# A change to a kernel

A Trainium2 kernel in raw Bass. Each change is traced through the code before it is run; then its result is given, and at the end why.

## The inputs

The reference program's inputs, by name, type and shape:

~~~text
x: float32 [4, 256, 256]
ctx_512: float32 [4, 256, 64]
L0_xattn_W0: float32 [8, 64, 32]
L0_xattn_a_self0: float32 [8, 32]
L0_xattn_a_neigh0: float32 [8, 32]
L0_xattn_b0: float32 [8, 32]
L0_xattn_W1: float32 [8, 256, 32]
L0_xattn_a_self1: float32 [8, 32]
L0_xattn_a_neigh1: float32 [8, 32]
L0_xattn_b1: float32 [8, 32]
L0_ffn_w_router: float32 [256, 8]
L0_ffn_w_gate: float32 [8, 256, 512]
L0_ffn_w_up: float32 [8, 256, 512]
L0_ffn_w_down: float32 [8, 512, 256]
L1_xattn_Wq: float32 [64, 64]
L1_xattn_Wk: float32 [64, 64]
L1_xattn_gamma_raw: float32 []
L1_ffn_ln1_w: float32 [256]
L1_ffn_ln2_w: float32 [256]
L1_ffn_Wq: float32 [256, 4096]
L1_ffn_Wk: float32 [256, 512]
L1_ffn_Wv: float32 [256, 512]
L1_ffn_Wo: float32 [4096, 256]
L1_ffn_Wr: float32 [256, 32]
L1_ffn_expert_bias: float32 [32]
L1_ffn_Wg: float32 [32, 256, 128]
L1_ffn_Wu: float32 [32, 256, 128]
L1_ffn_Wd: float32 [32, 128, 256]
L1_ffn_Wsg: float32 [256, 128]
L1_ffn_Wsu: float32 [256, 128]
L1_ffn_Wsd: float32 [128, 256]
~~~

## The kernel

This version passes the check below. Parts that the changes do not touch are left out, as marked.

~~~python
from contextlib import ExitStack
import numpy as np
import concourse.bass as bass
from concourse import mybir
P = 128
B, N, D = 4, 256, 256
T = B * N // P
NT = N // P
HC = D // P
FC = 64
GH, GO = 8, 32
E0, I0, K0 = 8, 512, 2
E1, I1, K1 = 32, 128, 8
TOPK = int(N * 0.3)
NH, KV, HD = 32, 4, 128
REP = NH // KV
EPS = 1e-5
MASK = 1e10
NEG = 0.2
ROW = 32
# ... lines 21 to 27 stand in the diff
GU = HC * I0
WROW = 3 * GU
ROUND = float(2 ** 23)
LEAD = 6
F32 = mybir.dt.float32
F32R = mybir.dt.float32r
BF16 = mybir.dt.bfloat16
I32 = mybir.dt.int32
ALU = mybir.AluOpType
ACT = mybir.ActivationFunctionType
X = mybir.AxisListType.X
def split_product(pe, out, lhs, rhs, first, last):
    pe.matmul(out, lhs[0], rhs[0], start=first, stop=False)
    pe.matmul(out, lhs[0], rhs[1], start=False, stop=False)
    return pe.matmul(out, lhs[1], rhs[0], start=False, stop=last)
def bcast(ap, where, count):
    return ap.unsqueeze(where).to_broadcast(
        list(ap.shape[:where]) + [count] + list(ap.shape[where:]))
class Chain:
    def __init__(self, eng, sem):
        self.eng, self.sem, self.n = eng, sem, 0
    def link(self, ins):
        self.n += 1
        ins.then_inc(self.sem, 1)
        self.eng.wait_ge(self.sem, self.n)
    def restart(self):
        self.eng.sem_clear(self.sem)
        self.n = 0
EARLY = ((0, 0), (1, 0), (2, 0), (0, 1), (1, 1), (2, 1), (3, 0), (3, 1))
# ... lines 57 to 66 left out
def build(nc, x, ctxT, W0, W1, a_self0, a_neigh0, a_self1, a_neigh1, b01,
          w_router, w_gate, w_up, w_down, WqT, WkT, gamma, ln1, ln2, Wq, Wk, Wv, Wo, Wr, ebias,
          Wg, Wu, Wd, ident_in, ind_in, rope_q, rope_k, causal_in, before_in, out):
    with ExitStack() as ctx:
# ... lines 71 to 74 left out
        bank = [ctx.enter_context(nc.psum_tensor(f"bank{i}", [P, 512], F32)) for i in range(8)]
# ... lines 76 to 92 left out
        rq = sb("rq", [P, 2, N])
# ... lines 94 to 98 left out
        work = sb("work", [P, N])
        top8 = sb("top8", [P, 8])
        gam = sb("gam", [P, 4])
        route = sb("route", [P, 6, T, E1])
        rcol = sb("rcol", [P, 4, T])
        padded = sb("padded", [P, T, 16])
        kept = sb("kept", [P, T, 16])
        rtop = sb("rtop", [P, T, 8])
        wt1 = sb("wt1", [P, E1 + 1, T])
        wr0 = sb("wr0", [P, HC, E0])
        wr1 = sb("wr1", [P, HC, E1])
        eb = sb("eb", [P, E1])
        sig = kv[:].rearrange("p j n -> p (j n)").rearrange("p (t n) -> p t n", t=T)
        kT = kv[:, 0, :]
        vt = kv[:, 1, :].rearrange("p (t n) -> p t n", t=T)
        flat = lambda a: a[:].rearrange("p a n -> p (a n)")
        adj = flat(norm).rearrange("p (a u n) -> p a u n", a=B, u=NT)
        h1T = flat(actT).rearrange("p (a c n) -> p a c n", a=B, c=HC)
        feat = (rq, rk)
        avec1 = flat(kv)[:, 0:2 * D].rearrange("p (a n) -> p a n", a=2)
        wa_tmp1 = flat(kv)[:, 2 * D:6 * D].rearrange("p (a n) -> p a n", a=4)
        hgT = flat(norm)[:, 0:2 * I0].rearrange("p (a c n) -> p a c n", a=2, c=I0 // P)
        x1T = route[:].rearrange("p a t e -> p (a t e)")[:, 0:2 * HC * N].rearrange("p (a c n) -> p a c n", a=2, c=HC)
        early = ctx.enter_context(ExitStack())
        def sb_early(name, shape, dt=F32):
            return early.enter_context(nc.sbuf_tensor(name, shape, dt))
        first_use = early.enter_context(ExitStack())
        avec = first_use.enter_context(nc.sbuf_tensor("avec", [P, 2, D], F32))
# ... lines 127 to 138 stand in the diff
        bT = sb_early("bT", [P, 2, HC])
        bT1 = sb_early("bT1", [P, 2, HC])
        wst0 = sb_early("wst0", [FC, TR])
        wst1 = sb_early("wst1", [P, HC, TR])
        ind = sb_early("ind", [TR, GH, P + PAD], F32R)
        st_parts = sb_early("st_parts", [TR, 2, N], F32R)
        edge_min = sb_early("edge_min", [P, RING, 2])
        neg_rstd = sb_early("neg_rstd", [P, T])
        row_sum = sb_early("row_sum", [P, 2, NT, QUAD])
        g_out = sb_early("g_out", [P, 2, N])
        g_exp = sb_early("g_exp", [P, N])
        g_pos = sb_early("g_pos", [P, 2, N])
        w_all = sb_early("w_all", [P, E0, 3, GU])
        early.close()
        wq_g = sb("wq_g", [P, HC, REP * HD])
        wk_g = sb("wk_g", [P, HC, HD])
        wv_g = sb("wv_g", [P, HC, HD])
        sparse = ctx.enter_context(ExitStack())
        def sb_sparse(name, shape, dt=F32):
            return sparse.enter_context(nc.sbuf_tensor(name, shape, dt))
        xg = sb_sparse("xg", [P, 3, D])
        xgT = sb_sparse("xgT", [P, 2, HC, P])
        gact = sb_sparse("gact", [P, 2, I0])
        hid = sb_sparse("hid", [P, 2, I0])
        yg = sb_sparse("yg", [P, 3, D])
        sb_sparse("ahead", [P, 2 * HC * (REP + 1) * HD])
        before = sb_sparse("before", [P, P + TILES])
        ones = sb_sparse("ones", [P, P])
# ... lines 167 to 209 left out
        rot_s = sb("rot_s", [P, 2, 512])
        qT = flat(norm).rearrange("p (a n) -> p a n", a=4)
        prob = sb("prob", [P, 4, 3 * P])
        pmin = sb("pmin", [P, 4, 2])
        psum_ = sb("psum_", [P, 4, 2])
        pinv = sb("pinv", [P, 4, 2])
        probT = sb("probT", [P, 2, 3 * P])
        nought = sb("nought", [P, 2 * D], BF16)
        norm2 = sb("norm2", [P, T // 2, D])
        ms = sb("ms", [P, T])
        rms = sb("rms", [P, T])
        wo_g = sb("wo_g", [P, REP, D])
        gate_w = sb("gate_w", [P, 2, HC, I1])
        up_w = sb("up_w", [P, 2, HC, I1])
        down_w = sb("down_w", [P, 2, I1 // P, D])
        x_rows = nc.dram_tensor("x_rows", (TILES * P, D), F32, kind="Internal").ap()
        y_rows = nc.dram_tensor("y_rows", (TILES * P, D), F32, kind="Internal").ap()
        S = {n: sem(n) for n in (
            "x_in", "ident_in", "const_in", "gat_in", "gat1_in", "sim_in", "w_all_in", "before_in",
            "zero_out", "xg_in0", "xg_in1", "xg_in2", "y_out0", "y_out1", "y_out2",
            *(f"tok_in{t}" for t in range(T)),
            "att_in", "wqk_in", "wv_in", "wo_in", "moe_in0", "moe_in1",
            "dve_held", "pe_held", "pool_held", "sp_held",
            "dve_chain", "pool_chain", "act_chain",
            "ctx_in", "ind_in", "x_lead", "x_var", "x_base", "x_rms", "ind_done", "zero_done", "wa_done", "sd_done", "row_zeroed",
            "chosen_done", "earlier_done", "count_ready", "slot_done", "owner_done", "rows_lead", "rows_out",
            "xg_turned", "xgT_copied", "gate_ready", "up_ready", "gact_done", "hid_done",
            "hid_turned", "hgT_copied", "y_ready", "y_copied", "tok_added", "sig_kept", "sig_scaled", "gam_half",
# ... lines 238 to 244 stand in the diff
            "logit_ready", "rexp_done", "rmax_done", "sq_done", "ms_done", "rms_done", "norm2_done", "norm2T_ready", "x3_added",
            "gu1", "silu1", "hid1", "down1", "acc1", "whi1", "wlo1", "hidf1", "hidh1", "actT_hi", "actT_lo",
            "wqk_hi", "wqk_lo", "wo_hi", "wo_lo",
            "q_ready", "q_swapped", "q_taken", "q_sin", "q_rot",
            "s_ready", "s_shift", "p_exp", "p_inv", "p_norm", "pT_ready", "pT_copied",
            "o_ready", "o_high", "o_copied", "o_used", "wo_added", "nought_set",
            "out_done")}
        expert_in = {1: (S["moe_in0"], S["moe_in1"])}
        mix = {
            1: dict(E=E1 + 1, IC=I1 // P, scale=1.0, wt=wt1, gu=S["gu1"], silu=S["silu1"],
                    hid=S["hid1"], down=S["down1"], acc=S["acc1"], whi=S["whi1"], wlo=S["wlo1"],
                    hidf=S["hidf1"], hidh=S["hidh1"], src=(Wg, Wu, Wd)),
        }
        ROUNDS = 2 * B
        UNITS = GH
# ... lines 260 to 271 stand in the diff
            return r if off == 0 and B <= r < ROUNDS else None
        def alphaT_copied(k):
# ... lines 274 to 280 stand in the diff
        AU = BLOCKS * BU
        JOBS = REP + 2
        JOB_AT = (-7, -6, -4, -3, -1, 1, 2, 4, 5, 7)
        FIRST, END = JOB_AT[0], AU + 7
        WQK_PARTS = [slice(0, HD)] + [slice(HD + 2 * HD * p, 3 * HD + 2 * HD * p) for p in range(REP // 2)]
        def placed(s, mod):
            if isinstance(s, int) and s < len(EARLY):
                e, half = EARLY[s]
                if e in (0, 3):
                    return half, (gate_0, up_0, down_0)
                return half, tuple(w[:, e % 2] for w in (gate_r, up_r, down_r))
            return mod % 2, tuple(w[:, mod // 2] for w in (gate_r, up_r, down_r))
        def turn2_bank(t):
            return (Q_BANK[0], Q_BANK[1], bank[1], bank[3])[t // 2][:, t % 2 * D:t % 2 * D + D]
        def logit_bank(half):
            return (Q_BANK[0] if half == 0 else bank[6])[:, 0:T // 2 * E1].rearrange("p (t e) -> p t e", t=T // 2)
        def unit_of(u):
            blk, rem = divmod(u, BU)
            return (blk, blk // 2, blk % 2) + divmod(rem, 2)
        def job_in(k, lag=0):
            n = next((n for n in range(BLOCKS * JOBS) if n // JOBS * BU + JOB_AT[n % JOBS] == k - lag), None)
            return None if n is None else (n, *divmod(n, JOBS))
        def turn_bank(t):
            return (W_BANK[t] if t < 2 else bank[2 + t]) if t < 4 else W_BANK[t % 2]
        def norm_rows(t):
            return norm[:, t, :] if t < 4 else norm_b[:, t - 4, :]
        def turned(blk, i):
            return blk * (REP + 1) + i - 1
        def wqk_part_in(k):
            g, p = divmod(k + 2 * BU - 4, 2 * BU)
            return (g, p // 2) if 1 <= g < KV and p % 2 == 0 and p // 2 < len(WQK_PARTS) else None
        def wo_part_in(k):
            if -6 <= k < REP - 6:
                return (0, (k + 6) // 2) if k % 2 == 0 else None
            g, p = divmod(k + 12, 2 * BU)
# ... lines 316 to 416 left out
        def _(pe):
# ... lines 418 to 431 left out
            def graph_attention():
                FEAT, MISC, ZB, PTB, OB = bank[0], bank[1], bank[2:4], bank[4:6], bank[6:8]
                pe.wait_ge(S["wa_done"], 1)
                pe.wait_ge(S["ctx_in"], 16)
                def sources(r):
                    layer, b = divmod(r, B)
# ... lines 438 to 440 left out
                def prep(r):
                    if r >= B:
                        pe.wait_ge(S["g_elu"], QUADS * (r - B + 1))
# ... lines 444 to 450 left out
                def features(r, nt):
                    if nt == 0 and r >= 1:
                        pe.wait_ge(S["feat_copied"], r)
                    if nt == 0 and r >= B + 3:
                        pe.wait_ge(S["x1_added"], r - B - 2)
                    ks, src = sources(r)
                    for c in range(ks):
                        mm = pe.matmul(FEAT[:, nt * D:nt * D + D], src(c)[:, nt * P:nt * P + P],
                                       w0[:] if r < B else w1[:, c, :], start=c == 0, stop=c == ks - 1)
                    mm.then_inc(S["feat_ready"], 1)
                def edges(k):
                    r, h = divmod(k, UNITS)
                    if k == 0:
                        pe.wait_ge(S["ind_done"], 1)
                    if h == 0:
                        pe.wait_ge(S["st_copied"], 2 * r + 2)
                    if k >= 2:
                        pe.wait_ge(S["z_copied"], k - 1)
                    pe.matmul(ZB[k % 2].rearrange("p (u n) -> p u n", u=NT), ind[:, h, 0:P],
                              bcast(st_parts[:, r % 2, :], 1, NT), start=True, stop=False)
                    for nt in range(NT):
                        mm = pe.matmul(ZB[k % 2][:, nt * N:nt * N + N].rearrange("p (u n) -> p u n", n=PAD),
                                       st_parts[:, r % 2, nt * P:nt * P + P],
                                       bcast(ind[:, h, P:], 1, N // PAD), start=False, stop=nt == NT - 1)
                    mm.then_inc(S["z_ready"], 1)
                def turn(k):
                    pe.wait_ge(S["alpha_done"], k + 1)
                    if k >= 2:
                        pe.wait_ge(*alphaT_copied(k - 2))
                    for mc in range(NT):
                        for nt in range(NT):
# ... lines 482 to 506 stand in the diff
                    if r > B:
                        pe.wait_ge(S["x1_added"], r - B)
                    for nt in range(NT):
                        for c in range(HC):
                            mm = pe.transpose(FEAT[:, nt * D + c * P:nt * D + c * P + P],
                                              x1T[:, r % 2, c, nt * P:nt * P + P], ident[:])
                    mm.then_inc(S["x1_ready"], 1)
                prep(0)
# ... lines 515 to 532 stand in the diff
                    if t < T:
                        pe.wait_ge(S["norm_done"], which * T + t + 1)
                        if which * T + t >= 2:
                            pe.wait_ge(S["normT_copied"], which * T + t - 1)
                        for c in range(HC):
                            mm = pe.transpose(bank[t % 2][:, c * P:c * P + P], norm[:, t, c * P:c * P + P], ident[:])
                        mm.then_inc(S["normT_ready"], 1)
                    if w is not None and t >= 2:
                        E = w.shape[2]
                        pe.wait_ge(S["normT_copied"], which * T + t - 1)
                        for c in range(HC):
                            mm = pe.matmul(bank[2][:, (t - 2) * E:(t - 1) * E], actT[:, c, (t - 2) * P:(t - 1) * P],
                                           w[:, c, :], start=c == 0, stop=c == HC - 1)
                if w is not None:
                    mm.then_inc(S["logit_ready"], 1)
            GB, UB, DB = bank[0:2], bank[2:4], bank[4:8]
            def gate_up(s, mod):
                m = mix[1]
                half, (gw, uw, dw) = placed(s, mod)
                if isinstance(s, int) and s < 6:
                    if s < AHEAD:
                        pe.wait_ge(m["wlo"], 3 * s + 3)
                    if s == 0:
                        pe.wait_ge(S["actT_lo"], 4)
                        pe.wait_ge(S["rexp_done"], 2)
                    if s < 2:
                        pe.wait_ge(S["s_shift"], AU - 1 + s)
                    if s == AHEAD:
                        pe.wait_ge(S["actT_lo"], 5)
# ... lines 562 to 687 left out
            def symmetric():
                pe.wait_ge(S["sig_kept"], T)
                for t in range(T):
                    b, nt = divmod(t, NT)
# ... lines 692 to 704 left out
            def attention():
                def project(n, blk, i):
                    g, half = divmod(blk, 2)
# ... lines 708 to 743 left out
                def turn(u):
                    pe.wait_ge(S["p_norm"], u + 1)
                    if u >= 1:
                        pe.wait_ge(S["pT_copied"], u)
                    for j in range(3):
                        mm = pe.transpose(PT_BANK[:, j * P:j * P + P], prob[:, u % 4, j * P:j * P + P], ident[:])
                    mm.then_inc(S["pT_ready"], 1)
                def weigh(u):
                    blk, g, half, r, b2 = unit_of(u)
                    t = NT * (2 * half + b2)
                    pe.wait_ge(S["pT_copied"], u + 1)
                    if u % BU == 0:
                        pe.wait_ge(S["q_taken"], blk * JOBS + 1)
                    if u >= 1:
                        pe.wait_ge(S["o_copied"], u)
                    pe.matmul(O_BANK[:, 0:N], vt[:, t, :], probT[:, u % 2, 0:N], start=True, stop=False)
                    pe.matmul(O_BANK[:, P:N], vt[:, t + 1, :], probT[:, u % 2, N:N + P],
                              start=False, stop=True).then_inc(S["o_ready"], 1)
# ... lines 762 to 779 left out
                for k in range(FIRST, END):
                    if 0 <= k - 2 < AU:
                        turn(k - 2)
                    if 0 <= k + 1 < AU:
                        scores(k + 1)
                    if (q := job_in(k)) is not None:
# ... lines 786 to 794 left out
                    if 0 <= k - 3 < AU:
                        weigh(k - 3)
# ... lines 797 to 801 left out
            graph_attention()
            pe.wait_ge(S["const_in"], 16 * 5)
            turn_norm(0, wr0)
            rank_slots()
            similarity()
            sparse_mixture()
            symmetric()
            for t in range(2):
                turn_rows_norm(t)
            attention()
            mixture()
        @block.scalar
        def _(act):
            chain = Chain(act, S["act_chain"])
            def roots(src, scale):
                act.activation(sd[:], src, ACT.Sqrt, bias=eps[:, 0:1], scale=scale).then_inc(S["sd_done"], 1)
            def graph_attention():
                FEAT, ZB, PTB = bank[0], bank[2:4], bank[4:6]
                def copy_z(k):
                    act.wait_ge(S["z_ready"], k + 1)
                    if k >= RING:
                        act.wait_ge(S["alphaT_ready"], k - RING + 1)
                    act.activation(alpha[:, k % RING, :], ZB[k % 2][:], ACT.Copy, scale=NEG if k % 2 else 1.0).then_inc(S["z_copied"], 1)
                def copy_features(r):
                    act.wait_ge(S["feat_ready"], NT * (r + 1))
                    act.activation(feat[r % 2].rearrange("p u c -> p (u c)"), FEAT[:], ACT.Copy
                                   ).then_inc(S["feat_copied"], 1)
                def exps(k):
# ... lines 830 to 836 stand in the diff
                                             accum_out=row_sum[:, j % 2, nt, k % QUAD:k % QUAD + 1])
                    ins.then_inc(S["alpha_done"], 1)
                def copy_T(k):
                    act.wait_ge(S["alphaT_ready"], k + 1)
                    j = k // QUAD
                    if j >= 2:
                        act.wait_ge(S["av_done"], j - 1)
                    act.activation(alphaT[:, j % 2, k % QUAD].rearrange("p m n -> p (m n)"), PTB[k % 2][:],
                                   ACT.Copy).then_inc(S["alphaT_act"], 1)
                def exp_out(j):
                    layer, c = j // QUADS // B, j % QUADS
                    act.wait_ge(S["g_norm"], j + 1)
                    if j >= 1:
                        act.wait_ge(S["g_elu"], j)
                    act.activation(g_exp[:], g_out[:, j % 2, :], ACT.Exp, bias=bT[:, layer, c:c + 1]
                                   ).then_inc(S["g_exps"], 1)
                act.wait_ge(S["ind_in"], 16)
                act.activation(ind[:], ind_f[:], ACT.Copy).then_inc(S["ind_done"], 1)
                copy_features(0)
# ... lines 856 to 868 stand in the diff
                act.wait_ge(expert_in[1][par], e * 24 + (48 - 24 * par))
                if isinstance(e, int) and e == 0:
                    act.wait_ge(S["q_ready"], BLOCKS * JOBS)
                if not isinstance(e, int) or e >= 3:
                    act.wait_ge(m["down"], e * 4 - 4)
                first = isinstance(e, int) and e in (0, 3)
                for w, r in ((gate_w[:, par], gate_0[:, 0] if first else gate_r[:, par, 0]),
                             (up_w[:, par], up_0[:, 0] if first else up_r[:, par, 0]),
                             (down_w[:, par], down_0[:, 0] if first else down_r[:, par, 0])):
                    act.activation(r, w, ACT.Copy).then_inc(m["whi"], 1)
            def gates(s, mod):
                m = mix[1]
                act.wait_ge(m["gu"], s + 1)
                if not isinstance(s, int) or s >= 2:
                    act.wait_ge(m["hid"], s - 1)
                act.activation(silu[:, mod % 2, :], bank[mod % 2][:], ACT.Silu, scale=m["scale"]).then_inc(m["silu"], 1)
            def mixture():
                last = 2 * mix[1]["E"] - 2
                def body(s, mod):
                    gates(s, mod)
                    if isinstance(s, int) and s == AHEAD:
                        exps_of_logits(1)
                    if mod % 2 == 0 and (not isinstance(s, int) or s < last):
                        high_parts(s // 2 + 1, (mod // 2 + 1) % 2)
                expert_steps(act, 2 * mix[1]["E"], body)
            def squares(t):
                act.wait_ge(S["wo_added"], 2 * (BLOCKS - 2) + t // 2 + 1)
                if t >= 1:
# ... lines 897 to 970 left out
            def attention():
# ... lines 972 to 987 left out
                def exps(u):
                    act.wait_ge(S["s_shift"], u + 1)
                    for nt in range(NT):
                        ins = act.activation(prob[:, u % 4, nt * P:nt * P + (nt + 1) * P],
                                             prob[:, u % 4, nt * P:nt * P + (nt + 1) * P], ACT.Exp,
                                             bias=pmin[:, u % 4, nt:nt + 1], scale=-1.0,
                                             accum_out=psum_[:, u % 4, nt:nt + 1])
                    ins.then_inc(S["p_exp"], 1)
                def copy_T(u):
                    act.wait_ge(S["pT_ready"], u + 1)
                    if u >= 2:
                        act.wait_ge(S["o_ready"], u - 1)
                    act.activation(probT[:, u % 2, :], PT_BANK[:, 0:3 * P], ACT.Copy).then_inc(S["pT_copied"], 1)
# ... lines 1001 to 1005 left out
                for k in range(FIRST, END):
                    if 0 <= k - 4 < AU:
                        high_out(k - 4)
                    if (q := job_in(k, 1)) is not None:
                        swap_halves(*q)
                    if 0 <= k - 2 < AU:
                        copy_T(k - 2)
                    if 0 <= k < AU:
                        exps(k)
                    if (part := wqk_part_in(k)) is not None:
                        high_weights(*part)
                    if (part := wo_part_in(k)) is not None:
# ... lines 1018 to 1073 left out
                scaled_copy(1, t, turn_bank(t))
            roots_out(1)
            for t in range(NT, 2 * NT):
                scaled_copy(1, t, turn_bank(t))
            attention()
            mixture()
        @block.gpsimd
        def _(pool):
            chain = Chain(pool, S["pool_chain"])
            pool.memset(minus_half[:], -0.5)
            pool.memset(sq[:], 0.0).then_inc(S["row_zeroed"], 1)
            def bias(b):
                pool.wait_ge(S["adj_ready"], b + 1)
                both = adj[:, b].rearrange("p u n -> p (u n)")
                pool.tensor_scalar(both, both, 1.0, MASK, ALU.add, ALU.mult).then_inc(S["adj_bias"], 1)
            def positive(j):
                layer, c = j // QUADS // B, j % QUADS
                pool.wait_ge(S["g_norm"], j + 1)
                pool.tensor_scalar(g_pos[:, j % 2, :], g_out[:, j % 2, :], bT1[:, layer, c:c + 1], -1.0,
                                   ALU.add, ALU.max).then_inc(S["g_max"], 1)
            def inverse(b):
                sl = slice(NT * b, NT * b + NT)
                pool.wait_ge(S["x_var"], b + 1)
                pool.tensor_scalar(sd[:, sl], mv[:, sl, 1], 1.0, EPS, ALU.mult, ALU.add).then_inc(S["x_base"], 1)
                pool.wait_ge(S["x_base"], b + 1)
                pool.tensor_tensor(rstd[:, sl], sd[:, sl], minus_half[:], ALU.pow).then_inc(S["x_rms"], 1)
            pool.wait_ge(S["row_zeroed"], 1)
            inverse(0)
# ... lines 1102 to 1108 stand in the diff
                    if k >= 2:
                        pool.wait_ge(S["z_pool"], k // 2)
                    pool.tensor_scalar(rest[:], alpha[:, k % RING, :], 1.0 / NEG - 1.0, 0.0, ALU.mult, ALU.min
                                       ).then_inc(S["z_rest"], 1)
                    pool.wait_ge(S["z_rest"], k // 2 + 1)
                    pool.tensor_tensor(alpha[:, k % RING, :], alpha[:, k % RING, :], rest[:], ALU.add
                                       ).then_inc(S["z_pool"], 1)
                if (r := starts_in(k, 4)) is not None and r < B:
                    bias(r)
                if k in (4, 6):
                    inverse(k // 2)
            def low_parts(e, par=None):
                m = mix[1]
                first = isinstance(e, int) and e in (0, 3)
                par = e % 2 if isinstance(e, int) else par
                for j, (w, r) in enumerate(((gate_w[:, par], gate_0[:] if first else gate_r[:, par]),
                                            (up_w[:, par], up_0[:] if first else up_r[:, par]),
                                            (down_w[:, par], down_0[:] if first else down_r[:, par]))):
                    pool.wait_ge(m["whi"], e * 3 + (j + 1))
                    pool.tensor_tensor(r[:, 1], w, r[:, 0].bitcast(F32), ALU.subtract).then_inc(m["wlo"], 1)
            def later_low_parts():
                m = mix[1]
                low_parts(3)
                pairs = (m["E"] - 4) // 2
                with pool.Fori(0, pairs) as i:
                    for par in range(2):
                        low_parts(i * 2 + (4 + par), par)
                for e in range(4 + 2 * pairs, m["E"]):
# ... lines 1137 to 1185 left out
            for k in range(FIRST, END):
                if (q := job_in(k, 1)) is not None:
                    sines(*q)
                if (part := wqk_part_in(k)) is not None:
                    low_weights(*part)
                if (part := wo_part_in(k)) is not None:
# ... lines 1192 to 1201 left out
        def _(dve):
# ... lines 1203 to 1224 left out
            def fold_second(i):
                j, c = divmod(i, HC)
# ... lines 1227 to 1234 left out
            def graph_attention():
                FEAT, MISC, PTB, OB = bank[0], bank[1], bank[4:6], bank[6:8]
# ... lines 1237 to 1257 left out
                    dve.wait_ge(S["st_ready"], r + 1)
                    dve.tensor_copy(st_parts[:, r % 2, :], MISC[0:TR, 0:N]).then_inc(S["st_copied"], 1)
                    dve.wait_ge(S["st_copied"], 2 * r + 1)
                    dve.tensor_tensor(st_parts[ROW:, r % 2, :], MISC[ROW:TR, 0:N], st_parts[ROW:, r % 2, :].bitcast(F32),
                                      ALU.subtract).then_inc(S["st_copied"], 1)
                def leak(k):
                    dve.wait_ge(S["z_copied"], k + 1)
                    dve.scalar_tensor_tensor(alpha[:, k % RING, :], alpha[:, k % RING, :], NEG, alpha[:, k % RING, :],
                                             ALU.mult, ALU.min).then_inc(S["z_dve"], 1)
                def edges(k):
                    r, h = divmod(k, UNITS)
                    dve.wait_ge(S["z_pool" if k % 2 else "z_dve"], k // 2 + 1)
                    if h == 0 and r < B:
                        dve.wait_ge(S["adj_bias"], r + 1)
                    for nt in range(NT):
                        ins = dve.tensor_tensor_reduce(
                            out=alpha[:, k % RING, nt * N:nt * N + N], in0=alpha[:, k % RING, nt * N:nt * N + N],
                            in1=adj[:, r % B, nt, :], scale=1.0, scalar=3.0e38, op0=ALU.add, op1=ALU.min,
                            accum_out=edge_min[:, k % RING, nt:nt + 1])
                    ins.then_inc(S["edge_done"], 1)
                def copy_T(k):
                    dve.wait_ge(S["alphaT_ready"], k + 1)
                    j = k // QUAD
                    if j >= 2:
                        dve.wait_ge(S["av_done"], j - 1)
                    dve.tensor_copy(alphaT[:, j % 2, k % QUAD].rearrange("p m n -> p (m n)"), PTB[k % 2][:]
                                    ).then_inc(S["alphaT_dve"], 1)
                def invert(j):
# ... lines 1286 to 1291 stand in the diff
                                      ).then_inc(S["g_norm"], 1)
                def elu(j):
                    r, c = divmod(j, QUADS)
                    dve.wait_ge(S["g_exps"], j + 1)
                    dve.wait_ge(S["g_max"], j + 1)
                    if r >= B + 2:
                        dve.wait_ge(S["x1_ready"], r - B - 1)
                    dst = h1T[:, r, c, :] if r < B else x1T[:, r % 2, c, :]
                    dve.scalar_tensor_tensor(dst, g_exp[:], 1.0, g_pos[:, j % 2, :],
                                             ALU.min, ALU.add).then_inc(S["g_elu"], 1)
                def add_x1(r):
                    b = r - B
                    rows = xs[:, NT * b:NT * b + NT, :].rearrange("p u c -> p (u c)")
                    dve.wait_ge(S["x1_ready"], b + 1)
                    dve.tensor_tensor(rows, FEAT[:], rows, ALU.add).then_inc(S["x1_added"], 1)
                measure(0)
                prep(0)
                measure(1)
                neighbours(0)
                for k in range(LAST):
                    if k in (2, 3):
                        measure(k)
                    if 4 <= k < 8:
# ... lines 1315 to 1337 stand in the diff
            def router0():
                R = lambda j: route[:, j, :, 0:E0]
                logits = bank[2][:, 0:T * E0].rearrange("p (t e) -> p t e", t=T)
                dve.wait_ge(S["logit_ready"], 1)
                chain.link(dve.tensor_reduce(rcol[:, 0, :], logits, X, ALU.max))
                dve.tensor_tensor(R(0), logits, bcast(rcol[:, 0, :], 2, E0), ALU.subtract).then_inc(S["rmax_done"], 1)
                dve.wait_ge(S["rexp_done"], 1)
                chain.link(dve.tensor_reduce(rcol[:, 1, :], R(0), X, ALU.add))
                chain.link(dve.reciprocal(rcol[:, 2, :], rcol[:, 1, :]))
                chain.link(dve.tensor_tensor(padded[:, :, 0:E0], R(0), bcast(rcol[:, 2, :], 2, E0), ALU.mult))
                for t in range(T):
                    dve.max(rtop[:, t, :], padded[:, t, 0:8])
                chain.link(dve.engine_nop())
                chain.link(dve.memset(rtop[:, :, K0:8], -1.0))
                for t in range(T):
                    dve.match_replace(kept[:, t, :], rtop[:, t, :], padded[:, t, :], -2.0)
                chain.link(dve.engine_nop())
                dve.tensor_tensor(chosen, kept[:, :, 0:E0], padded[:, :, 0:E0], ALU.not_equal).then_inc(S["chosen_done"], 1)
                dve.wait_ge(S["chosen_done"], 1)
                flat2 = lambda a: a[:].rearrange("p e t -> p (e t)")
                dve.tensor_tensor_scan(flat2(earlier), flat2(same_e), flat2(marks), 0.0, ALU.mult, ALU.add
                                       ).then_inc(S["earlier_done"], 1)
                weight, place, rank = (spread[:, j] for j in range(3))
                count, tiles, end, start = (tally[:, j, :] for j in range(4))
                dve.scalar_tensor_tensor(weight, chosen, 0.25, padded[:, :, 0:E0], ALU.mult, ALU.mult)
                dve.wait_ge(S["count_ready"], 1)
                chain.link(dve.tensor_scalar(count, bank[3][:, T * E0:(T + 1) * E0], P / 2 - 0.5, 1.0 / P, ALU.add, ALU.mult))
                chain.link(dve.tensor_scalar(count, count, ROUND, None, ALU.add))
# ... lines 1366 to 1421 left out
            def sparse_mixture():
# ... lines 1423 to 1425 left out
                for j in range(TILES):
# ... lines 1427 to 1431 left out
                    for n in range(each * j, min(each * j + each, T * steps)):
                        keep_top(*divmod(n, steps))
# ... lines 1434 to 1575 left out
            def attention():
# ... lines 1577 to 1643 left out
                for k in range(FIRST, END):
# ... lines 1645 to 1650 left out
                    if (q := job_in(k, 2)) is not None:
                        rotate(*q)
                    if (q := job_in(k, 1)) is not None:
# ... lines 1654 to 1717 left out
    before = np.zeros((P, P + TILES), np.float32)
# ... lines 1719 to 1750 left out
~~~

## The check

Each version is built for the chip and then run in the instruction-level simulator with its race detector on. The run must end, and the outputs must be finite and agree with the reference within bounds. A version can fail by a data race, a semaphore race, a deadlock, NaN or inf, wrong values, a read of memory that it has not written, or a refusal by the build. The simulator fills memory that was never written with NaN and refuses most reads of bytes that still belong to an earlier tile. The race detector takes semaphore waits and drains, with what follows from them, as order. Queue order serves between TensorE's matmuls and transposes, except in the row-tile case below; on another engine it does not order a compute instruction's write after an earlier compute instruction's read, whatever the distance. It also counts as data races, when nothing orders them, two engines on one PSUM bank and 32-partition quadrant, reads included; two matmuls from different row tiles of one tiling mode into one bank and quadrant; and two Pool instructions in which different Q7 cores both read or both write the same 16 partitions, the cores being counted from each operand's start partition. A wait on an engine's compute instruction covers its earlier compute instructions. Most reads of SBUF or PSUM bytes last written under another tensor's name are refused, padding included.

## Change 1, to the kernel above

~~~diff
--- before.py
+++ after.py
@@ -21,7 +21,7 @@
 TR = ROW + 2 * GH
 QUAD = 4
 PAD = 16
-RING = 6
+RING = 7
 O_RING = 6
 SLOTS = B * N * K0
 TILES = (SLOTS + E0 * (P - 1)) // P
@@ -127,12 +127,12 @@
         wa_tmp = first_use.enter_context(nc.sbuf_tensor("wa_tmp", [P, 2, D], F32))
         first_use.close()
         alpha = sb_early("alpha", [P, RING, 2 * N])
-        rest = sb_early("rest", [P, 2 * N])
         ctx_all = sb_early("ctx_all", [FC, B * N])
         first_use = early.enter_context(ExitStack())
         qkT = first_use.enter_context(nc.sbuf_tensor("qkT", [FC, 2, B * N], F32))
         ind_f = first_use.enter_context(nc.sbuf_tensor("ind_f", [TR, GH, P + PAD], F32))
         first_use.close()
+        rest = sb_early("rest", [P, 2 * N])
         alphaT = sb_early("alphaT", [P, 2, QUAD, NT, N])
         w0 = sb_early("w0", [FC, D])
         w1 = sb_early("w1", [P, HC, D])
@@ -238,7 +238,7 @@
             "qk_ready", "qk_copied", "sim_ready", "sim_copied", "sig_done", "gam_done",
             "st_ready", "feat_ready", "feat_copied", "st_copied", "adj_ready",
             "adj_bias", "z_ready", "z_copied", "z_rest", "z_pool", "z_dve", "edge_done", "alpha_done", "alphaT_ready",
-            "alphaT_act", "alphaT_dve", "row_inv", "av_done", "g_norm", "g_max", "g_exps", "g_elu",
+            "alphaT_act", "alphaT_dve", "row_inv", "inv_spread", "av_done", "g_norm", "g_max", "g_exps", "g_elu",
             "x1_ready", "x1_added",
             "rstd_done", "norm_done", "normT_ready", "normT_copied",
             "aT_ready", "aT_used", "tok_var", "tok_sd", "x3_var", "x3_sd",
@@ -260,12 +260,12 @@
         QUADS = GH // QUAD
         ALL = ROUNDS * UNITS
         ALLQ = ROUNDS * QUADS
-        LAST = ALL + 11
+        LAST = ALL + 12
         def starts_in(k, lead):
             r, off = divmod(k + lead, UNITS)
             return r if off == 0 and 1 <= r < ROUNDS else None
         def quad_at(k, lag):
-            j, off = divmod(k - lag - 9, QUAD)
+            j, off = divmod(k - lag - 10, QUAD)
             return j if off == 0 and 0 <= j < ALLQ else None
         def round_at(k, lag):
             r, off = divmod(k - lag, UNITS)
@@ -274,7 +274,7 @@
             mine = [u for u in range(k + 1) if copied_by_dve(u) == copied_by_dve(k)]
             return S["alphaT_dve" if copied_by_dve(k) else "alphaT_act"], len(mine)
         def copied_by_dve(k):
-            return k % 2 == 1 and k % 16 != 15
+            return k % 2 == 0 and k % 16 != 14
         Q_BANK, S_BANK, PT_BANK, O_BANK, W_BANK = bank[0:2], bank[2:4], bank[4], bank[5], bank[6:8]
         BLOCKS = 2 * KV
         BU = 2 * REP
@@ -482,25 +482,28 @@
                             mm = pe.transpose(PTB[k % 2][:, mc * N + nt * P:mc * N + nt * P + P],
                                               alpha[:, k % RING, nt * N + mc * P:nt * N + mc * P + P], ident[:])
                     mm.then_inc(S["alphaT_ready"], 1)
-                def weigh(j):
-                    r, c = divmod(j, QUADS)
-                    for h4 in range(QUAD):
-                        pe.wait_ge(*alphaT_copied(QUAD * j + h4))
-                    if c == 0:
-                        pe.wait_ge(S["feat_copied"], r + 1)
+                def spread_inverses(j):
                     if j >= 2:
                         pe.wait_ge(S["g_norm"], j - 1)
-                    for mc in range(NT):
-                        for h4 in range(QUAD):
-                            h = QUAD * c + h4
-                            pe.matmul(OB[j % 2][h4 * GO:(h4 + 1) * GO, 0:N], feat[r % 2][:, mc, h * GO:(h + 1) * GO],
-                                      alphaT[:, j % 2, h4, mc, :], start=mc == 0, stop=mc == NT - 1)
                     pe.wait_ge(S["row_inv"], j + 1)
                     for nt in range(NT):
                         for h4 in range(QUAD):
                             mm = pe.matmul(OB[j % 2][h4 * GO:(h4 + 1) * GO, N + nt * P:N + nt * P + P],
                                            row_sum[:, j % 2, nt, h4:h4 + 1].to_broadcast([P, GO]), ident[:], start=True, stop=True)
-                    mm.then_inc(S["av_done"], 1)
+                    mm.then_inc(S["inv_spread"], 1)
+                def weigh(j, mc):
+                    r, c = divmod(j, QUADS)
+                    if mc == 0:
+                        for h4 in range(QUAD):
+                            pe.wait_ge(*alphaT_copied(QUAD * j + h4))
+                        if c == 0:
+                            pe.wait_ge(S["feat_copied"], r + 1)
+                    for h4 in range(QUAD):
+                        h = QUAD * c + h4
+                        mm = pe.matmul(OB[j % 2][h4 * GO:(h4 + 1) * GO, 0:N], feat[r % 2][:, mc, h * GO:(h + 1) * GO],
+                                       alphaT[:, j % 2, h4, mc, :], start=mc == 0, stop=mc == NT - 1)
+                    if mc == NT - 1:
+                        mm.then_inc(S["av_done"], 1)
                 def turn_x1(r):
                     pe.wait_ge(S["g_elu"], QUADS * (r + 1))
                     pe.wait_ge(S["feat_copied"], min(r + 3, ROUNDS))
@@ -515,18 +518,21 @@
                 for nt in range(NT):
                     features(0, nt)
                 for k in range(-1, LAST):
-                    if (r := starts_in(k, 4)) is not None:
+                    if (r := starts_in(k, 5)) is not None:
                         prep(r)
-                    if 0 <= k - 4 < ALL:
-                        turn(k - 4)
+                    if 0 <= k - 5 < ALL:
+                        turn(k - 5)
                     if 0 <= k + 1 < ALL:
                         edges(k + 1)
                     for nt in range(NT):
-                        if (r := starts_in(k, 3 - nt)) is not None:
+                        if (r := starts_in(k, 4 - 4 * nt)) is not None:
                             features(r, nt)
-                    if (j := quad_at(k, 0)) is not None:
-                        weigh(j)
-                    if (r := round_at(k, 17)) is not None:
+                    if (j := quad_at(k, -1)) is not None:
+                        spread_inverses(j)
+                    for mc in range(NT):
+                        if (j := quad_at(k, mc)) is not None:
+                            weigh(j, mc)
+                    if (r := round_at(k, 18)) is not None:
                         turn_x1(r)
             def turn_norm(which, w=None):
                 for t in range(T + 2):
@@ -830,7 +836,7 @@
                     act.wait_ge(S["edge_done"], k + 1)
                     j = k // QUAD
                     if j >= 2:
-                        act.wait_ge(S["av_done"], j - 1)
+                        act.wait_ge(S["inv_spread"], j - 1)
                     for nt in range(NT):
                         ins = act.activation(alpha[:, k % RING, nt * N:nt * N + N], alpha[:, k % RING, nt * N:nt * N + N],
                                              ACT.Exp, bias=edge_min[:, k % RING, nt:nt + 1], scale=-1.0,
@@ -856,13 +862,13 @@
                 for k in range(LAST):
                     if k < ALL:
                         copy_z(k)
-                    if 0 <= k - 3 < ALL:
-                        exps(k - 3)
-                    if 0 <= k - 5 < ALL and not copied_by_dve(k - 5):
-                        copy_T(k - 5)
-                    if (j := quad_at(k, 1)) is not None:
+                    if 0 <= k - 4 < ALL:
+                        exps(k - 4)
+                    if 0 <= k - 6 < ALL and not copied_by_dve(k - 6):
+                        copy_T(k - 6)
+                    if (j := quad_at(k, 2)) is not None:
                         exp_out(j)
-                    if (r := starts_in(k, 1)) is not None:
+                    if (r := starts_in(k, -1)) is not None:
                         copy_features(r)
             def high_parts(e, par):
                 m = mix[1]
@@ -1102,7 +1108,7 @@
             bias(0)
             inverse(1)
             for k in range(LAST):
-                if (j := quad_at(k, 1)) is not None:
+                if (j := quad_at(k, 2)) is not None:
                     positive(j)
                 if k < ALL and k % 2:
                     pool.wait_ge(S["z_copied"], k + 1)
@@ -1286,6 +1292,7 @@
                     dve.wait_ge(S["alpha_done"], QUAD * j + QUAD)
                     dve.reciprocal(row_sum[:, j % 2], row_sum[:, j % 2]).then_inc(S["row_inv"], 1)
                 def divide(j):
+                    dve.wait_ge(S["inv_spread"], j + 1)
                     dve.wait_ge(S["av_done"], j + 1)
                     chain.link(dve.tensor_copy(g_pos[:, j % 2, :], OB[j % 2][:, N:2 * N]))
                     dve.tensor_tensor(g_out[:, j % 2, :], OB[j % 2][:, 0:N], g_pos[:, j % 2, :], ALU.mult
@@ -1315,23 +1322,23 @@
                         fold_second(k - 4)
                     if k == 8:
                         finish_second()
-                    if 0 <= k - 2 < ALL:
-                        edges(k - 2)
+                    if 0 <= k - 3 < ALL:
+                        edges(k - 3)
                     if 0 <= k - 1 < ALL and (k - 1) % 2 == 0:
                         leak(k - 1)
-                    if 0 <= k - 5 < ALL and copied_by_dve(k - 5):
-                        copy_T(k - 5)
+                    if 0 <= k - 6 < ALL and copied_by_dve(k - 6):
+                        copy_T(k - 6)
                     if (r := starts_in(k, 6)) is not None and r < B:
                         neighbours(r)
-                    if (r := starts_in(k, 4)) is not None:
+                    if (r := starts_in(k, 5)) is not None:
                         prep(r)
                     if (j := quad_at(k, -2)) is not None:
                         invert(j)
-                    if (j := quad_at(k, 1)) is not None:
+                    if (j := quad_at(k, 2)) is not None:
                         divide(j)
-                    if (j := quad_at(k, 2)) is not None:
+                    if (j := quad_at(k, 3)) is not None:
                         elu(j)
-                    if (r := round_at(k, 18)) is not None:
+                    if (r := round_at(k, 19)) is not None:
                         add_x1(r)
                 chain.restart()
                 dve.wait_ge(S["x1_added"], B)
~~~

### Trace

1. Hunks in order, all in SBUF, PSUM banks 0 to 7 and the graph-attention semaphores.
 - `RING` 6 to 7: `alpha` and `edge_min` gain a slot.
 - `rest` is allocated after `first_use.close()`, over the start of `qkT`.
 - New semaphore `inv_spread`.
 - `LAST` = 64+12 = 76; `quad_at` base 9 to 10; `copied_by_dve` takes even units except 14 mod 16.
 - `weigh` is split into `spread_inverses(j)` and `weigh(j, mc)` on `OB` (banks 6, 7).
 - The PE loop moves prep, turn, features, weigh and turn_x1.
 - Scalar `exps` waits `inv_spread`; the scalar, Pool and vector loops shift; `divide` gains a wait.

2. Layout. One `alpha` slot is 512 × 4 = 2048 B, and so is `rest`. Alpha+rest was 7 × 2048, alpha alone is now 7 × 2048, so `ctx_all`, `qkT` and `ind_f` keep their addresses. `rest` sits on bytes 0 to 2047 of `qkT`, `alphaT` on 2048 to 18431, which still lies over the rest of `qkT` and `ind_f` (12800 B). Later early tensors rise 2048 B. The total cannot be formed from the printed lines; the growth is small.

3. Can Pool write `rest` while `qkT` is still read? The first write is at k=1, after `pool.wait_ge(S["z_copied"], k + 1)` = 2. That covers the scalar engine through `copy_z(1)` and TensorE through `edges(1)`. `bias(0)` earlier waits `adj_ready` 1, covering the vector engine through `neighbours(0)`. A reader later than that, such as `neighbours(2)` at k=10, would already have met `alphaT` over `qkT`: the old code wrote all 8192 B of it by steps 5 to 8. The users of `qkT` are in left-out lines, but nothing printed reads it past this point. `rest` is written by the first `tensor_scalar` before its own read, which waits `z_rest`.

4. Do the shifted later tensors meet anything new? From the same base, the printed post-`early` tensors reach: `wq_g`..`wv_g` 10240, through `ahead` 45056, `before` 45660, `ones` 46172. `w_all` now starts near 52472 instead of 50424, so there is more room below it. `before` now lies over `ind`/`st_parts` rather than over `st_parts`/`g_out`; those finish earlier in the loop than `g_out`. Its load's wait is left out, as is whatever sits above `w_all`'s end.

5. Alpha ring. `copy_z(k)` for k ≥ 7 waits `alphaT_ready` k−6, so `turn(k-7)`, the slot's last reader, is done. At k=7: slot 0, value 1, given at TensorE step 5. At k=63: slot 0, value 57, `turn(56)`. `edge_min` follows: `edges(k)` waits `z_dve` or `z_pool`, both after `z_copied`, hence after `exps(k-7)`.

6. Per-unit pipeline against hang. TensorE runs `edges(k)` at step k−1, scalar `copy_z(k)` at k, leak at k+1 or Pool at k, vector `edges(k)` at k+3, `exps(k)` at k+4, `turn(k)` at k+5, `copy_T(k)` at k+6. Each step needs only earlier steps, or the same step on an engine already ahead. `turn(k)` waits the copy of k−2, at step k+4. Pool's `positive(j)` at 4j+12 waits `g_norm` from the vector step 4j+12; that step needs Pool only through unit 4j+9. No cycle.

7. Copy split. `alphaT_copied` recomputes its list with the same predicate, so counts match: unit 12 is DVE number 7, unit 14 is scalar number 8 (1,3,5,7,9,11,13,14). Unit 14 goes to bank 4 on the scalar engine; `turn(14)` waits copy 12 and `turn(16)` waits copy 14, so no bank is shared. Slot reuse waits `av_done` j−1, now given after mc=1 of `weigh(j-2)`.

8. Does the split accumulation lose its partial sum? For j=0: spread at step 9, `weigh(0,0)` at 10, `weigh(0,1)` at 11, spread(1) at 13 in the other bank. For j=15: 69, 70, 71. The Trainium skill's PSUM page states that a first matmul clears written bits, not data, over the bank × quadrant. The spread inverses are complete when mc=0 clears the bits, so their data stays; mc=0 sets bits on columns 0 to 255 of its quadrant, and no start lands in bank j%2 before mc=1 adds.

9. Removed waits. The old `weigh` waited `g_norm` j−1 for the bank; that wait now precedes the spread, which comes first in TensorE order. `row_inv` stays before the row_sum reads. `exps` for j ≥ 2 waits `inv_spread` j−1, meaning spread(j−2) has read `row_sum[:, j % 2]`. At j=2 that is value 1 from TensorE step 9, while `exps(8)` runs at step 12. `divide` waits both `inv_spread` and `av_done`, at 4j+12 against TensorE 4j+11. `inv_spread` has one incrementing engine and no clear.

10. `g_out` and `g_pos` reuse. `divide(j)` follows `elu(j-2)`, which waited `g_exps` and `g_max`; the chained wait in `divide(j-1)` at 4j+8 comes after `elu(j-2)` at 4j+5 and so covers its read.

11. Feature bank with nt split. `features(r,0)` is at 8r−4, `features(r,1)` at 8r, the copy at 8r+1 after `feat_ready` 2(r+1). The next first half waits `feat_copied`. `feat[r % 2]` was read last by `weigh(2r-3, 1)` at step 8r−1, before `features(r,1)` whose count the copy awaits: ordered by exactly one step. For r=7, step 52 waits `x1_added` 1 from vector step 51, which needs `turn_x1(4)` at step 50, which waits `feat_copied` 7 from scalar step 49. `turn_x1(5)` at 58 waits `feat_copied` 8 (step 57). No cycle and no overlap.

12. Prep and tail. `prep(1)` is at step 3 on both engines; `st_parts[r % 2]` was last read by `edges(8r-9)`, ahead of TensorE's `prep(r)` and so covered by `st_ready`. `prep(4)` at 27 needs `g_elu` 2 from step 17. Last `turn_x1(7)` is at 74 and `add_x1(7)` at 75, inside `LAST` = 76; last `elu(15)` at 73.

13. Weighing. No count, slot or bank order fails. The riskiest access is `copy_features` overwriting `feat[r % 2]`, closed by `act.wait_ge(S["feat_ready"], NT * (r + 1))` after the last `weigh`; the moved `rest` over `qkT` rests partly on left-out lines. The forecast is that it passes.

Verdict before the run: it passes the check (chance of passing: 83 in 100).

### Result

The version passed the check. It also gave the right result on a Trainium2 chip.

## Why change 1 passed

A near version failed with a data race:

~~~text
RaceCondition: Single-core race (core 0)
WRITE(rq) without proper synchronization with prior op READ(rq) which is PE instruction #133, but this WRITE is only synchronized with PE instructions through #132.
Prior Instruction I-483 :  PE Matmult out=[dt.float32@bank7_set:[[512, 32], [1, 256]]] in=[dt.float32@alphaT_set+2304:[[4096, 128], [1, 256]], dt.float32@rq_set+384:[[512, 128], [1, 32]]] start_tensor_calc=False stop_tensor_calc=True tile_size=(128, 32) tile_position=(0, 0) 
[cut]
~~~

From that version to this one (the hunks that bear on the fault; 9 others are left out):

~~~diff
--- before.py
+++ after.py
@@ -526,5 +526,5 @@
                         edges(k + 1)
                     for nt in range(NT):
-                        if (r := starts_in(k, 5 - 4 * nt)) is not None:
+                        if (r := starts_in(k, 4 - 4 * nt)) is not None:
                             features(r, nt)
                     if (j := quad_at(k, -1)) is not None:
@@ -867,7 +867,7 @@
                     if 0 <= k - 6 < ALL and not copied_by_dve(k - 6):
                         copy_T(k - 6)
-                    if (j := quad_at(k, 3)) is not None:
+                    if (j := quad_at(k, 2)) is not None:
                         exp_out(j)
-                    if (r := starts_in(k, 0)) is not None:
+                    if (r := starts_in(k, -1)) is not None:
                         copy_features(r)
             def high_parts(e, par):
~~~

The riskiest place is `copy_features(r)` overwriting `feat[r % 2]` while `weigh(2r-3, 1)` still reads it. That `weigh` is issued at TensorE step 8r-1. With `starts_in(k, 4 - 4 * nt)`, `features(r, 1)` is issued at 8r, so `act.wait_ge(S["feat_ready"], NT * (r + 1))` covers every `weigh` matmul. The scalar loop also does `copy_z(8r+1)` before the copy, and its `z_ready` comes from `edges(8r+1)` at TensorE step 8r.

The near version had `5 - 4 * nt`, putting `features(r, 1)` at 8r-1, where it precedes `weigh` in the loop body. Its copy stood at step 8r, whose `copy_z(8r)` reaches only `edges(8r)`, also before that `weigh`. The message agrees: the write to `rq` is covered through #132, but the read is #133. The operands `alphaT_set+2304` and `rq_set+384` give slot 1, mc=1, h=4: the first matmul of `weigh(j, 1)` for an odd j in an even round, likely j=1 against `copy_features(2)`. The writer is cut from the message, so it is likely the scalar copy.

The deciding rule is in the check: a wait on an engine's compute instruction covers its earlier compute instructions, not later ones. The chip run of this version was right; no chip run of the near version is shown.

The trace in hindsight. Step 11 decided it, naming the tightest margin: "ordered by exactly one step". It missed a further cover, `copy_z(8r+1)`.

Step 3 is false in "A reader later than that": `neighbours(1)` runs at k=2, after the first `rest` write is allowed at k=1, while the old `alphaT` copies reached `qkT` only from step 5. Its body is left out; the pass settles that doubt for the simulator.

Step 4 leaned on left-out lines for the load of `before` and the space above `w_all`; the build's success settles the space.

To carry over. When a software-pipelined loop moves a producer relative to an older reader of the buffer its consumer overwrites, check issue order inside the same step: the consumer's wait covers only TensorE instructions issued before the signalling one.
